# A change to a kernel

A Trainium2 kernel in raw Bass. Each change is traced through the code before it is run; then its result is given, and at the end why.

## The inputs

From the reference program:

~~~python
kernel_name = 'mk_early_fusion_d2_tok_img768_r4_ed4753'
~~~

The reference program's inputs, by name, type and shape:

~~~text
x: float32 [2, 32, 128, 128]
txt: float32 [2, 32, 192]
L0_tok_conv_w: float32 [128, 32, 8, 8]
L0_tok_conv_b: float32 [128]
L0_tok_ln1_g: float32 [2, 128]
L0_tok_ln1_b: float32 [2, 128]
L0_tok_qkv_w: float32 [2, 128, 1536]
L0_tok_out_w: float32 [2, 512, 128]
L0_tok_out_b: float32 [2, 128]
L0_tok_ln2_g: float32 [2, 128]
L0_tok_ln2_b: float32 [2, 128]
L0_tok_ff1_w: float32 [2, 128, 512]
L0_tok_ff1_b: float32 [2, 512]
L0_tok_ff2_w: float32 [2, 512, 128]
L0_tok_ff2_b: float32 [2, 128]
L0_tok_lnf_g: float32 [128]
L0_tok_lnf_b: float32 [128]
L0_tok_head_w: float32 [128, 192]
L0_tok_head_b: float32 [192]
L0_attn_w_qkv: float32 [576, 192]
L0_attn_w_proj: float32 [192, 192]
L0_attn_b_proj: float32 [192]
L0_ffn_norm_w: float32 [192]
L0_ffn_router_w: float32 [8, 192]
L0_ffn_gate_w: float32 [8, 384, 192]
L0_ffn_up_w: float32 [8, 384, 192]
L0_ffn_down_w: float32 [8, 192, 384]
L1_attn_ln1_g: float32 [8, 192]
L1_attn_ln1_b: float32 [8, 192]
L1_attn_qw: float32 [8, 12, 16, 16]
L1_attn_qb: float32 [8, 12, 16]
L1_attn_kw: float32 [8, 12, 16, 16]
L1_attn_kb: float32 [8, 12, 16]
L1_attn_vw: float32 [8, 12, 16, 16]
L1_attn_vb: float32 [8, 12, 16]
L1_attn_ln2_g: float32 [8, 192]
L1_attn_ln2_b: float32 [8, 192]
L1_attn_w1: float32 [8, 768, 192]
L1_attn_b1: float32 [8, 768]
L1_attn_w2: float32 [8, 192, 768]
L1_attn_b2: float32 [8, 192]
L1_ffn_gate_weight: float32 [8, 192]
L1_ffn_w1: float32 [8, 192, 768]
L1_ffn_b1: float32 [8, 768]
L1_ffn_w2: float32 [8, 768, 192]
L1_ffn_b2: float32 [8, 192]
~~~

## The kernel

This version passes the check below. Parts that the changes do not touch are left out, as marked.

~~~python
from contextlib import ExitStack
import numpy as np
import concourse.bass as bass
from concourse import mybir
F32 = mybir.dt.float32
F32R = mybir.dt.float32r
I32 = mybir.dt.int32
ALU = mybir.AluOpType
ACT = mybir.ActivationFunctionType
AX = mybir.AxisListType
B = 2
D = 192
CH = (128, 64)
TILE = 96
NT = 3
TILES = B * NT
TOK = NT * TILE
# ... lines 18 to 27 left out
HEADS, DH = 12, 16
E1, F1, F1C = 8, 384, 3
LAYERS, MLP, MLPC = 8, 768, 6
HALF = D // 2
# ... lines 32 to 39 left out
C_CONVB = 0
# ... lines 41 to 45 left out
P_BQ = 4
P_N = P_BQ + 4
M_B1 = 4
M_N = M_B1 + MLPC
def build(nc, a, out, stop=99):
# ... lines 51 to 55 left out
    with ctx:
        bank = ctx.enter_context(nc.psum_tensor("bank", [128, 8, 512], F32))
        ident = sb("ident", [128, 128])
# ... lines 59 to 70 left out
        xn = sb("xn", [TILE, TILES, D])
        xT = sb("xT", [128, 2, B, TOK])
# ... lines 73 to 126 left out
        def norm_apply(dve, src, dst, rows, norm):
            dve.wait_ge(rstd_ready, norm + 1)
            for i in range(TILES):
                r = rows[i % NT]
                nc.vector.tensor_scalar(dst(i), src(i), mv[0:r, i, 0:1], rstd[0:r, i:i + 1],
                                        ALU.subtract, ALU.mult).then_inc(normed, 1)
# ... lines 133 to 158 left out
        a_w = sb("a_w", [128, 2, 3 * D])
        a_proj_w = sb("a_proj_w", [128, 2, D])
        a_row = sb("a_row", [TILE, D])
        router_w = sb("router_w", [128, 2, E1])
# ... lines 163 to 165 left out
        m_cols = sb("m_cols", [128, M_N])
# ... lines 167 to 169 left out
        w1 = sb("w1", [128, 2, MLP])
        w2 = sb("w2", [128, MLPC, D])
        gate2_w = sb("gate2_w", [128, 2, E2])
# ... lines 173 to 202 left out
        txt_in = sem("txt_in")
# ... lines 204 to 231 left out
        def tokenizer_sync(sp):
# ... lines 233 to 242 left out
            for b in range(B):
                sp.dma_start(H[T_ROWS[2]:TILE, b * NT + 2, :], a["txt"][b]).then_inc(txt_in, 16)
        def tokenizer_tensor(pe):
# ... lines 246 to 259 left out
            for l in range(T_LAYERS):
# ... lines 261 to 277 left out
                for c in range(IC):
                    nc.tensor.matmul(bank[:, 4 + c, :].rearrange("p (b n) -> p b n", b=B),
                                     t_qkv_w[:, l, INNER + c * 128:INNER + (c + 1) * 128],
                                     xT[:, 0, :, 0:IMG], start=True, stop=True).then_inc(tkT_done, 1)
# ... lines 282 to 337 left out
                for c in range(FC):
                    nc.tensor.matmul(bank[:, c, :].rearrange("p (b n) -> p b n", b=B), t_ff1_w[:, l, c * 128:(c + 1) * 128],
                                     xT[:, 0, :, 0:IMG], start=True, stop=True).then_inc(tff1_done, 1)
# ... lines 341 to 360 left out
        def tokenizer_scalar(act):
            act.wait_ge(cols_in, 16)
            act.wait_ge(conv_done, 1)
            nc.scalar.activation(convT[:, :, :].rearrange("p b n -> p (b n)"), bank[:, 0, :], ACT.Identity,
                                 bias=cols[:, C_CONVB:C_CONVB + 1]).then_inc(convT_ready, 1)
            for l in range(T_LAYERS):
# ... lines 367 to 370 left out
                for i in range(TILES):
                    act.wait_ge(tv_done, l * TILES + i + 1)
                    nc.scalar.activation(tok_tile(tv, i), bank[0:T_ROWS[i % NT], i % 4, :], ACT.Copy).then_inc(tv_copied, 1)
                for b in range(B):
                    for c in range(IC):
                        act.wait_ge(tk_maxed, l * IC + c + 1)
                        nc.scalar.activation(tkT[:, c, b, :], bank[:, 4 + c, b * IMG:(b + 1) * IMG], ACT.Exp,
                                             bias=tk_max[:, c, b:b + 1],
                                             accum_out=tk_sum[:, c, b:b + 1]).then_inc(tk_exp, 1)
                for i in range(TILES):
                    act.wait_ge(tk_turned, l * TILES + i + 1)
                    nc.scalar.activation(tok_tile(tk, i), bank[0:T_ROWS[i % NT], i % 4, :], ACT.Copy).then_inc(tk_ready, 1)
                for c in range(IC):
                    act.wait_ge(tq_turned, l * IC + c + 1)
                    nc.scalar.activation(tqT[:, c, :, :].rearrange("p b n -> p (b n)"), bank[:, 4 + c, :],
                                         ACT.Copy).then_inc(tqT_ready, 1)
                for c in range(IC):
                    act.wait_ge(tatt_done, l * IC + c + 1)
                    nc.scalar.activation(tqT[:, c, :, :].rearrange("p b n -> p (b n)"), bank[:, 4 + c, :],
                                         ACT.Copy).then_inc(tatt_ready, 1)
                for c in range(FC):
                    act.wait_ge(tff1_done, l * FC + c + 1)
                    nc.scalar.activation(tqT[:, c, :, :].rearrange("p b n -> p (b n)"), bank[:, c, :], ACT.Gelu,
                                         bias=cols[:, c0 + 4 + c:c0 + 5 + c]).then_inc(tff1_act, 1)
# ... lines 395 to 397 left out
        def tokenizer_vector(dve):
# ... lines 399 to 408 left out
            for l in range(T_LAYERS):
                c0 = C_T + l * C_T_N
                norm_stats(dve, step, lambda i: tok_tile(X, i), T_ROWS, 2 * l)
                norm_apply(dve, lambda i: tok_tile(X, i), lambda i: xn[0:T_ROWS[i % NT], i, 0:DT], T_ROWS, 2 * l)
                turned_out(dve, IMG, 1, turn_base(2 * l, 0), lambda c: cols[:, c0:c0 + 1], lambda c: cols[:, c0 + 1:c0 + 2])
                for i in range(TILES):
# ... lines 415 to 418 left out
                    nc.vector.tensor_tensor(tok_tile(tq, i).rearrange("p (h d) -> p h d", h=T_HEADS), q,
                                            tq_max[0:r, i, :].unsqueeze(2).to_broadcast([r, T_HEADS, T_DH]),
                                            ALU.subtract).then_inc(tq_maxed, 1)
# ... lines 422 to 452 left out
                norm_apply(dve, lambda i: tok_tile(X, i), lambda i: xn[0:T_ROWS[i % NT], i, 0:DT], T_ROWS, 2 * l + 1)
# ... lines 454 to 466 left out
            norm_apply(dve, lambda i: tok_tile(X, i), lambda i: xn[0:T_ROWS[i % NT], i, 0:DT], T_ROWS, 2 * T_LAYERS)
# ... lines 468 to 489 left out
        gate_up_parts = lb("gate_up_parts", [128, 2, 2, 2 * F1], F32R)
        down_parts = lb("down_parts", [128, 2, F1C, D], F32R)
        m_in = lb("m_in", [TILE, TILES, D])
        m_prob = lb("m_prob", [TILE, E1, TILES])
        m_work = lb("m_work", [TILE, TILES, E1])
        m_pick = lb("m_pick", [TILE, TILES, E1])
        m_rest = lb("m_rest", [TILE, TILES, E1])
        m_p = lb("m_p", [TILE, TILES, E1])
# ... lines 498 to 500 left out
        xA_parts = lb("xA_parts", [128, 2, B, TOK], F32R)
        xB_parts = lb("xB_parts", [128, B, TOK], F32R)
        hid_parts = lb("hid_parts", [128, MLPC, B, TOK], F32R)
        layer_tensors = ExitStack()
        def rb(name, shape, dt=F32):
            return layer_tensors.enter_context(nc.sbuf_tensor(name, shape, dt))
        R = rb("R", [TILE, TILES, D])
# ... lines 508 to 513 stand in the diff
        minus_max = rb("minus_max", [TILE, NT, HEADS], F32R)
        shift_rows = rb("shift_rows", [HEADS // 2, 2, TOK], F32R)
        probs = rb("probs", [128, 4, 2, TOK])
        v_ext = rb("v_ext", [128, TILES, HEADS, 32])
        hidT = rb("hidT", [128, MLPC, TOK])
# ... lines 519 to 522 left out
        a_in = sem("a_in")
# ... lines 524 to 527 left out
        def attn_sync(sp):
            sp.dma_start(a_w[:, 0, :], a["a_w"][0:128]).then_inc(a_in, 16)
            sp.dma_start(a_w[0:64, 1, :], a["a_w"][128:D]).then_inc(a_in, 16)
            sp.dma_start(a_proj_w[:, 0, :], a["a_proj_w"][0:128]).then_inc(a_in, 16)
            sp.dma_start(a_proj_w[0:64, 1, :], a["a_proj_w"][128:D]).then_inc(a_in, 16)
            sp.dma_start(a_row[:, :], a["a_row"].to_broadcast([TILE, D])).then_inc(a_in, 16)
        def two_chunks(out_ap, lhs, rhs):
            for c in range(2):
                last = nc.tensor.matmul(out_ap, lhs(c), rhs(c), start=(c == 0), stop=(c == 1))
            return last
        def attn_tensor(pe):
            turn(pe, xn, full, 2, normed, NORM_A * TILES)
            pe.wait_ge(a_in, 80)
            pe.wait_ge(xT_ready, turn_base(TURN_A, 1))
            for m in range(2):
                for b in range(B):
                    last = two_chunks(bank[0:CH[m], 2 * m + b, 0:TOK],
                                      lambda c: a_w[:, c, m * 128:m * 128 + CH[m]],
                                      lambda c: xT[:, c, b, :])
                last.then_inc(a_q_done, 1)
            for i in range(TILES):
# ... lines 549 to 551 left out
                two_chunks(bank[0:TILE, 4 + i % 4, 0:2 * D], lambda c: xT[:, c, b, j * TILE:(j + 1) * TILE],
                           lambda c: a_w[:, c, D:3 * D]).then_inc(tv_done, 1)
            for b in range(B):
                for m in range(2):
                    n = CH[m]
# ... lines 557 to 569 left out
            for b in range(B):
                for m in range(2):
                    n = CH[m]
# ... lines 573 to 577 left out
            for i in range(TILES):
# ... lines 579 to 582 left out
                two_chunks(bank[0:TILE, i % 4, 0:D], lambda c: a_attT[0:CH[c], c, b, j * TILE:(j + 1) * TILE],
                           lambda c: a_proj_w[0:CH[c], c, :]).then_inc(tproj_done, 1)
        def attn_scalar(act):
            for m in range(2):
                act.wait_ge(a_q_done, m + 1)
                nc.scalar.activation(a_qT[0:CH[m], m, :, :], bank[0:CH[m], 2 * m:2 * m + 2, 0:TOK],
                                     ACT.Copy).then_inc(a_qT_ready, 1)
            for i in range(TILES):
                act.wait_ge(tv_done, T_TILES + i + 1)
                nc.scalar.activation(a_kv[:, i, :], bank[0:TILE, 4 + i % 4, 0:2 * D], ACT.Copy).then_inc(tv_copied, 1)
            for b in range(B):
                for m in range(2):
                    act.wait_ge(tatt_done, T_LAYERS * IC + b * 2 + m + 1)
                    nc.scalar.activation(a_attT[0:CH[m], m, b, :], bank[0:CH[m], 4 + b * 2 + m, 0:TOK],
                                         ACT.Copy).then_inc(a_att_ready, 1)
        def attn_vector(dve):
            def step(ins):
                linked(dve, ins)
            dve.wait_ge(txt_in, 16 * B)
            dve.wait_ge(x_ready, T_TILES + TILES)
            norm_stats(dve, step, lambda i: H[:, i, :], full, NORM_A)
            norm_apply(dve, lambda i: H[:, i, :], lambda i: xn[:, i, :], full, NORM_A)
            turned_out(dve, TOK, 2, turn_base(TURN_A, 0))
            dve.wait_ge(a_in, 80)
# ... lines 607 to 611 left out
            for m in range(2):
                n = CH[m]
                dve.wait_ge(a_qT_ready, m + 1)
                nc.vector.tensor_reduce(a_qsum[0:n, m, :], a_qT[0:n, m, :, :], AX.X, ALU.add, apply_absolute_value=True)
            for b in range(B):
                for m in range(2):
                    n = CH[m]
# ... lines 619 to 631 left out
        router_in = sem("router_in")
        gate_up_in = sem("gate_up_in")
        down_in = sem("down_in")
# ... lines 635 to 637 left out
        x_hi = sem("x_hi")
        x_lo = sem("x_lo")
        w_hi = sem("w_hi")
        w_lo = sem("w_lo")
# ... lines 642 to 652 left out
        def load_gate_up(sp, e):
            sp.dma_start(gate_up_w[:, 0, :], of_expert(a["gate_up_a"], e)).then_inc(gate_up_in, 16)
            for r in (0, 64):
                sp.dma_start(gate_up_w[r:r + 64, 1, :], of_expert(a["gate_up_b"], e)).then_inc(gate_up_in, 16)
        def mix_sync(sp):
            sp.dma_start(router_w[:, 0, :], a["router"][0:128]).then_inc(router_in, 16)
            sp.dma_start(router_w[0:64, 1, :], a["router"][128:D]).then_inc(router_in, 16)
            load_gate_up(sp, 0)
            sp.dma_start(down_w[:, :, :], a["down"][0]).then_inc(down_in, 16)
        def mix_sync_loop(sp):
            with sp.Fori(0, E1 - 1) as e:
                sp.wait_ge(w_lo, 2 * e + 1)
                load_gate_up(sp, e + 1)
                sp.wait_ge(w_lo, 2 * e + 2)
                sp.dma_start(down_w[:, :, :], a["down"][bass.ds(e + 1, 1)].rearrange("e p c n -> (e p) c n")).then_inc(down_in, 16)
# ... lines 668 to 679 left out
        def five_passes(out_ap, parts, columns, b):
            passes = ((parts[:, 0, 0, columns], xA_parts[:, 0, b, :]), (parts[:, 0, 0, columns], xA_parts[:, 1, b, :]),
                      (parts[:, 1, 0, columns], xA_parts[:, 0, b, :]), (parts[:, 0, 1, columns], xB_parts[:, b, :]),
                      (parts[:, 1, 1, columns], xB_parts[:, b, :]))
            for k, (w, x) in enumerate(passes):
                last = nc.tensor.matmul(out_ap, w, x, start=(k == 0), stop=(k == len(passes) - 1))
            return last
        def input_high(act, norms):
            for b in range(B):
                for c in range(2):
                    act.wait_ge(xT_ready, turn_base(TURN_A, norms) + 2 * b + c + 1)
                    nc.scalar.activation(xB_parts[:, b, :] if c else xA_parts[:, 0, b, :], xT[:, c, b, :], ACT.Copy).then_inc(x_hi, 1)
        def input_low(dve, base):
            for b in range(B):
                dve.wait_ge(x_hi, base + 2 * b + 1)
                nc.vector.tensor_tensor(xA_parts[:, 1, b, :], xT[:, 0, b, :], xA_parts[:, 0, b, :].bitcast(F32),
                                        ALU.subtract).then_inc(x_lo, 1)
                dve.wait_ge(x_hi, base + 2 * b + 2)
                nc.vector.tensor_tensor(xB_parts[64:128, b, :], xT[64:128, 1, b, :], xB_parts[64:128, b, :].bitcast(F32),
                                        ALU.subtract).then_inc(x_lo, 1)
        def mix_tensor(pe):
            turn_twice(pe, NORM_M + 1)
            pe.wait_ge(router_in, 32)
# ... lines 703 to 708 left out
            pe.wait_ge(x_lo, 4)
            with pe.Fori(0, E1) as e:
                pe.wait_ge(w_lo, 2 * e + 1)
# ... lines 712 to 722 left out
                pe.wait_ge(w_lo, 2 * e + 2)
# ... lines 724 to 738 left out
        def mix_scalar(act):
            def weights_high(e, down):
                if down:
                    act.wait_ge(down_in, e * 16 + 16)
                    nc.scalar.activation(down_parts[:, 0, :, :], down_w[:, :, :], ACT.Copy).then_inc(w_hi, 1)
                else:
                    act.wait_ge(gate_up_in, e * 48 + 48)
                    nc.scalar.activation(gate_up_parts[:, 0, :, :], gate_up_w[:, :, :], ACT.Copy).then_inc(w_hi, 1)
            def high(e, k):
                m, b = MIDS[k]
                act.wait_ge(mid_ready, e * len(MIDS) + k + 1)
                nc.scalar.activation(hid_parts[:, m, b, :], siluT[:, m % 2, b, :], ACT.Copy).then_inc(mid_hi, 1)
# ... lines 751 to 777 left out
        def softmax8(dve, step, logits, mixture, shape):
            step(nc.vector.tensor_reduce(m_one[:, :], logits, AX.X, ALU.max))
            nc.vector.tensor_tensor(m_work[:, :, :], logits, m_one[:, :].unsqueeze(2).to_broadcast(shape),
                                    ALU.subtract).then_inc(exp8_in, 1)
# ... lines 782 to 785 left out
        def mix_vector(dve):
# ... lines 787 to 789 left out
            def weights_low(e, down, quarter=None):
                raw, parts = (down_w, down_parts) if down else (gate_up_w, gate_up_parts)
                if down or quarter == 0:
                    dve.wait_ge(w_hi, 2 * e + 1 + down)
                c, n = (slice(0, F1C), slice(0, D)) if down else (quarter // 2, slice(quarter % 2 * F1, (quarter % 2 + 1) * F1))
                last = nc.vector.tensor_tensor(parts[:, 1, c, n], raw[:, c, n], parts[:, 0, c, n].bitcast(F32), ALU.subtract)
                if down or quarter == 3:
                    last.then_inc(w_lo, 1)
            def low(e, k):
                m, b = MIDS[k]
                dve.wait_ge(mid_hi, e * len(MIDS) + k + 1)
                nc.vector.tensor_tensor(hid_parts[:, F1C + m, b, :], siluT[:, m % 2, b, :], hid_parts[:, m, b, :].bitcast(F32),
                                        ALU.subtract).then_inc(mid_lo, 1)
# ... lines 803 to 827 left out
            norm_apply(dve, lambda i: m_in[:, i, :], lambda i: xn[:, i, :], full, NORM_M + 1)
            for b in range(B):
                for c in range(2):
                    dve.wait_ge(turned, turn_base(TURN_A, 1) + 2 * b + c + 1)
                    nc.vector.tensor_scalar(xT[:, c, b, :], bank[:, 4 + 2 * b + c, 0:TOK], cols[:, C_NORMW + c:C_NORMW + c + 1],
                                            None, ALU.mult).then_inc(xT_ready, 1)
            input_low(dve, 0)
# ... lines 835 to 839 left out
            softmax8(dve, step, bank[0:TILE, 6, 0:TILES * E1].rearrange("p (i e) -> p i e", e=E1), 1, shape)
# ... lines 841 to 854 left out
            with dve.Fori(0, E1 - 1) as e:
                run(e, False)
            run(E1 - 1, True)
            dve.wait_ge(m_added, E1 * TILES)
        def pair(name):
            return [sem(f"{name}{b}") for b in range(B)]
        l_qkv_in = sem("l_qkv_in")
        l_pvec_in = sem("l_pvec_in")
        l_mvec_in = sem("l_mvec_in")
        w1_in = sem("w1_in")
        w2_in = sem("w2_in")
# ... lines 866 to 875 left out
        xT_up = pair("xT_up")
# ... lines 877 to 894 left out
        up_done1 = pair("up_done1")
# ... lines 896 to 900 left out
        ROWS = NT * GROUPS
        QK_UNITS = 4
        PARTS = 3
        STEPS = QUADS * NT
# ... lines 905 to 910 stand in the diff
            def norm(self, b, n, second): pass
            def apply(self, b, n, second): pass
            def turn(self, b, n, second): pass
            def weight_parts(self, n): pass
            def input_parts(self, b, n): pass
            def query(self, b, n, u): pass
            def split(self, b, n, u): pass
            def stack(self, b, n, c): pass
            def values(self, b, n, j): pass
            def row(self, b, n, u): pass
            def shift(self, b, n, c): pass
            def scores(self, b, n, k): pass
            def exps(self, b, n, k): pass
            def weigh(self, b, n, k): pass
# ... lines 925 to 930 stand in the diff
            def load_mlp(self, n): pass
        def project(s, b, n):
            s.norm(b, n, 0)
            s.apply(b, n, 0)
# ... lines 935 to 944 left out
                s.values(b, n, j)
        def mlp(s, b, n):
            s.turn_back(b, n, QUADS - 1)
            s.merge(b, n, QUADS - 1)
# ... lines 949 to 954 stand in the diff
                s.down(b, n, k)
        def half(s, b, n, mlp_of, project_of):
            o = 1 - b
            for u in range(ROWS):
# ... lines 959 to 964 stand in the diff
                    if u == MERGE_AT + 1:
                        s.merge(o, mlp_of, QUADS - 1)
                        s.norm(o, mlp_of, 1)
                    if u == APPLY_AT:
# ... lines 969 to 974 stand in the diff
                        s.down(o, mlp_of, u - DOWN_AT)
            s.shift(b, n, 1)
            if mlp_of is not None:
                for k in range(ROWS - DOWN_AT, DOWNS):
                    s.down(o, mlp_of, k)
# ... lines 980 to 1020 left out
        def end(s):
            half(s, 1, LAYERS - 1, LAYERS - 1, None)
            mlp(s, 1, LAYERS - 1)
        def one(name, n):
            t = a[name][bass.ds(n, 1)] if not isinstance(n, int) else a[name][n:n + 1]
# ... lines 1026 to 1032 stand in the diff
            sp.dma_start(l_qkv_w[0:HALF, :, :].rearrange("p c n -> p (c n)"), one("qkv", n)).then_inc(l_qkv_in, 16)
        def load_project_vectors(sp, n):
            sp.dma_start(p_cols[:, :], one("p_cols", n)).then_inc(l_pvec_in, 16)
            sp.dma_start(p_row[:, :], one("p_row", n).to_broadcast([TILE, D])).then_inc(l_pvec_in, 16)
        def load_mlp_vectors(sp, n):
            sp.dma_start(m_cols[:, :], one("m_cols", n)).then_inc(l_mvec_in, 16)
            sp.dma_start(m_row[:, :], one("m_row", n).to_broadcast([TILE, D])).then_inc(l_mvec_in, 16)
        def layers_sync(sp):
# ... lines 1041 to 1043 left out
            load_w1(sp, 0)
            load_w2(sp, 0)
        def layers_sync_loop(sp):
            class Sync(Steps):
                def stack(self, b, n, c):
# ... lines 1049 to 1051 left out
                    picks = (slice(0, 3, 2), slice(0, 4, 3), slice(1, 3))
                    for part, pick in enumerate(picks):
                        heads = slice(c * HEADS // 2, (c + 1) * HEADS // 2)
                        sp.dma_start(qk_stack[DH * part:DH * (part + 1), b, heads, :, :].bitcast(F32),
                                     qk_parts[:, c, pick, :].bitcast(F32)).then_inc(stacked[b], 16)
                def shift(self, b, n, c):
                    sp.wait_ge(shift_copied[b], 2 * n + c + 1)
# ... lines 1059 to 1071 stand in the diff
                    sp.wait_ge(down_done1[1], n * NT + NT)
                    load_w2(sp, n + 1)
            s = Sync()
# ... lines 1075 to 1092 stand in the diff
                def turn(self, b, n, second):
                    chunks = CH if second else (HALF, HALF)
                    for j in range(NT):
                        pe.wait_ge(l_normed[b], (2 * n + second) * NT + j + 1)
                        for c in range(2):
# ... lines 1098 to 1103 stand in the diff
                    c, which = divmod(u, 2)
                    if which == 0:
                        pe.wait_ge(p_ready[b], P_READY[b] * n + P_WEIGHTS[b] + 3 + c)
                    if u >= 2:
                        pe.wait_ge(lo_ready[b], n * QK_UNITS + u - 1)
                    for w, x in ((0, 0), (0, 1), (1, 0)):
                        last = nc.tensor.matmul(bank[0:HALF, SIDE + which, 0:TOK],
# ... lines 1111 to 1113 left out
                def values(self, b, n, j):
# ... lines 1115 to 1118 left out
                    for c in range(2):
                        last = nc.tensor.matmul(bank[0:TILE, SIDE + j % 2, c * HALF:(c + 1) * HALF],
# ... lines 1121 to 1171 left out
                def turn_back(self, b, n, o):
                    pe.wait_ge(o_copied[b], n * QUADS + o + 1)
                    for j in range(NT):
                        last = nc.tensor.transpose(bank[0:TILE, 4 + o % 2, j * 128:(j + 1) * 128],
                                                   oT[:, o % 2, j * TILE:(j + 1) * TILE], ident[:, :])
# ... lines 1177 to 1188 stand in the diff
                        pe.wait_ge(w2_in, n * 16 + 16)
                        pe.wait_ge(gelu_ready[b], n * MLPC + MLPC)
                    if k == 4:
                        pe.wait_ge(r_ready[b], n * NT + 1)
                    for c in range(second * MLPC // 2, (second + 1) * MLPC // 2):
                        last = nc.tensor.matmul(bank[0:TILE, SIDE + j % 2, 0:D], hidT[:, c, j * TILE:(j + 1) * TILE], w2[:, c, :],
                                                start=(c == 0), stop=(c == MLPC - 1))
                    if second:
# ... lines 1197 to 1200 left out
            with pe.Fori(0, LAYERS - 1) as n:
                body(s, n)
            end(s)
        def layers_scalar(act):
            class Scalar(Steps):
                def turn(self, b, n, second):
# ... lines 1207 to 1216 stand in the diff
                def input_parts(self, b, n):
                    for c in range(2):
                        act.wait_ge(p_ready[b], P_READY[b] * n + P_WEIGHTS[b] + c + 1)
                        nc.scalar.activation(pT_parts[0:HALF, 0, c, :], pT[0:HALF, c, :], ACT.Copy).then_inc(p_high[b], 1)
                def split(self, b, n, u):
                    c, which = divmod(u, 2)
                    act.wait_ge(qk_done[b], n * QK_UNITS + u + 1)
                    nc.scalar.activation(qk_parts[:, c, 2 * which, :], bank[0:HALF, SIDE + which, 0:TOK], ACT.Identity,
                                         bias=p_cols[0:HALF, P_BQ + u:P_BQ + u + 1]).then_inc(hi_ready[b], 1)
                def shift(self, b, n, c):
                    act.wait_ge(shift_turned[b], 2 * n + c + 1)
                    nc.scalar.activation(shift_rows[:, c, :], bank[0:HEADS // 2, 5, 0:TOK], ACT.Copy).then_inc(shift_copied[b], 1)
                def exps(self, b, n, k):
                    for u in (2 * k, 2 * k + 1):
# ... lines 1231 to 1233 left out
                        nc.scalar.activation(probs[0:TILE, u % 4, :, :], bank[0:TILE, 2 * (u % 2):2 * (u % 2) + 2, 0:TOK], ACT.Exp,
                                             scale=float(DH) ** -0.5).then_inc(probs_ready[b], 1)
                def up(self, b, n, m):
                    if m == 0:
                        act.wait_ge(l_mvec_in, n * 32 + 32)
                    act.wait_ge(up_done1[b], n * MLPC + m + 1)
                    nc.scalar.activation(hidT[:, m, :], bank[:, SIDE + m % 2, 0:TOK], ACT.Gelu,
                                         bias=m_cols[:, M_B1 + m:M_B1 + m + 1]).then_inc(gelu_ready[b], 1)
# ... lines 1242 to 1244 left out
            with act.Fori(0, LAYERS - 1) as n:
                body(s, n)
            end(s)
        def layers_pool(pool):
            class Pool(Steps):
                def norm(self, b, n, second):
                    t = slice(b * NT, (b + 1) * NT)
                    k = 2 * n + second + 1
# ... lines 1253 to 1256 left out
                def turn(self, b, n, second):
                    if second:
                        pool.wait_ge(l_mvec_in, n * 32 + 32)
# ... lines 1260 to 1285 left out
            with pool.Fori(0, LAYERS - 1) as n:
                body(s, n)
            end(s)
        def layers_vector(dve):
            class Vector(Steps):
                def norm(self, b, n, second):
# ... lines 1292 to 1298 left out
                def apply(self, b, n, second):
                    dve.wait_ge(l_rstd[b], 2 * n + second + 1)
                    for i in range(b * NT, (b + 1) * NT):
                        nc.vector.tensor_scalar(xn[:, i, :], R[:, i, :], mv[:, i, 0:1], rstd[:, i:i + 1],
                                                ALU.subtract, ALU.mult).then_inc(l_normed[b], 1)
                def turn(self, b, n, second):
                    if not second:
                        dve.wait_ge(l_pvec_in, n * 32 + 32)
                        for c in range(2):
                            dve.wait_ge(l_turned[b], 4 * n + c + 1)
                            nc.vector.tensor_scalar(pT[0:HALF, c, :], bank[0:HALF, SIDE + c, 0:TOK], p_cols[0:HALF, c:c + 1],
                                                    p_cols[0:HALF, 2 + c:3 + c], ALU.mult, ALU.add).then_inc(p_ready[b], 1)
                def weight_parts(self, n):
                    dve.wait_ge(p_high[0], P_HIGH[0] * n + 1)
                    nc.vector.tensor_tensor(qk_w_parts[:, 1, :, :], l_qkv_w[:, :, 0:2 * HALF],
                                            qk_w_parts[:, 0, :, :].bitcast(F32), ALU.subtract).then_inc(p_ready[0], 1)
                def input_parts(self, b, n):
                    for c in range(2):
# ... lines 1317 to 1322 stand in the diff
                    hi, lo = 2 * which, 2 * which + 1
                    nc.vector.scalar_tensor_tensor(qk_parts[:, c, lo, :], bank[0:HALF, SIDE + which, 0:TOK],
                                                   p_cols[0:HALF, P_BQ + u:P_BQ + u + 1], qk_parts[:, c, hi, :].bitcast(F32),
                                                   ALU.add, ALU.subtract).then_inc(lo_ready[b], 1)
                def values(self, b, n, j):
                    dve.wait_ge(v_done[b], n * NT + j + 1)
                    nc.vector.tensor_tensor(v_ext[0:TILE, b * NT + j, :, 0:DH],
                                            bank[0:TILE, SIDE + j % 2, 0:D].rearrange("p (h d) -> p h d", d=DH),
# ... lines 1331 to 1349 left out
                def down(self, b, n, k):
                    j, second = divmod(k, 2)
                    if not second:
# ... lines 1353 to 1356 left out
                    nc.vector.tensor_tensor(R[:, b * NT + j, :], R[:, b * NT + j, :], bank[0:TILE, SIDE + j % 2, 0:D],
# ... lines 1358 to 1364 left out
            nc.vector.tensor_copy(ident_r[:, :], ident[0:TILE, 0:TILE])
# ... lines 1366 to 1369 left out
            with dve.Fori(0, LAYERS - 1) as n:
                s.step, counted = loop_linker(dve, layer_link, n * LINKS)
                body(s, n)
            assert counted[0] == LINKS, counted
# ... lines 1374 to 1398 left out
        g_in = sem("g_in")
# ... lines 1400 to 1404 left out
        gate_ready = sem("gate_ready")
        gate_turned = sem("gate_turned")
        gateT_ready = sem("gateT_ready")
        hid2_hi = sem("hid2_hi")
# ... lines 1409 to 1415 stand in the diff
        def mix2_sync(sp):
            sp.dma_start(gate2_w[:, 0, :], a["gate2"][0:128]).then_inc(g_in, 16)
            sp.dma_start(gate2_w[0:64, 1, :], a["gate2"][128:D]).then_inc(g_in, 16)
            sp.dma_start(b2_rows[:, :], a["mix_b2"]).then_inc(g_in, 16)
            sp.dma_start(b1_cols[:, :, :], a["mix_b1"]).then_inc(g_in, 16)
            sp.dma_start(digits[:, :, :], a["digits"].to_broadcast([TILE, DIGITS, TRIES])).then_inc(g_in, 16)
# ... lines 1422 to 1426 left out
        def mix2_tensor(pe):
            turn_twice(pe, NORM_E)
            pe.wait_ge(g_in, 80)
            pe.wait_ge(xT_ready, turn_base(TURN_A, 3))
            for i in range(TILES):
                b, j = divmod(i, NT)
                last = two_chunks(bank[0:TILE, 0, i * E2:(i + 1) * E2], lambda c: xT[:, c, b, j * TILE:(j + 1) * TILE],
                                  lambda c: gate2_w[:, c, :])
# ... lines 1435 to 1444 left out
            for i in range(TILES):
                last = nc.tensor.transpose(bank[0:E2, i // NT, (i % NT) * TILE:(i % NT + 1) * TILE], s_gate[:, :, i],
                                           ident[0:TILE, 0:TILE])
# ... lines 1448 to 1453 left out
            with pe.Fori(0, E2) as e:
                pe.wait_ge(w_lo, e * 2 + W_BASE + 1)
                for m in range(H2C):
# ... lines 1457 to 1460 left out
                    for b in range(B):
                        last = five_passes(bank[:, 2 * (m % 4) + b, 0:TOK], up2_parts, slice(m * 128, (m + 1) * 128), b)
                    last.then_inc(up2_done, 1)
                pe.wait_ge(w_lo, e * 2 + W_BASE + 2)
                for i in range(TILES):
                    b, j = divmod(i, NT)
                    tokens = slice(j * TILE, (j + 1) * TILE)
# ... lines 1468 to 1478 left out
                    last.then_inc(down2_done, 1)
        def mix2_scalar(act):
            def weights_high(e, down):
                if down:
# ... lines 1483 to 1489 stand in the diff
                if m in VECTOR_HIGH:
                    return
                act.wait_ge(act2_ready, e * len(HIDS) + k + 1)
                nc.scalar.activation(hid_parts[:, m, b, :], mid2[:, m % RING2, b, :], ACT.Copy).then_inc(hid2_hi, 1)
            def run(e, last):
# ... lines 1495 to 1497 left out
                for m in range(H2C):
# ... lines 1499 to 1503 left out
                    bias = b1_cols[:, e, m:m + 1] if last else b1_cols[:, bass.ds(e, 1), m:m + 1].rearrange("p e m -> p (e m)")
                    for b in (slice(0, B),) if m < H2C - 1 else (slice(0, 1), slice(1, B)):
                        nc.scalar.activation(mid2[:, m % RING2, b, :], bank[:, 2 * (m % 4) + b.start:2 * (m % 4) + b.stop, 0:TOK],
                                             ACT.Gelu_apprx_tanh, bias=bias).then_inc(act2_ready, 1)
# ... lines 1508 to 1516 left out
            act.wait_ge(g_in, 80)
# ... lines 1518 to 1522 left out
        def mix2_vector(dve):
# ... lines 1524 to 1526 left out
            def weights_low(e, down, quarter=None):
                raw, parts = (w2, down2_parts) if down else (w1, up2_parts)
                if down or quarter == 0:
                    dve.wait_ge(w_hi, e * 2 + W_BASE + 1 + down)
                half = H2 // 2
                c, n = (slice(0, H2C), slice(0, D)) if down else (quarter // 2, slice(quarter % 2 * half, (quarter % 2 + 1) * half))
                last = nc.vector.tensor_tensor(parts[:, 1, c, n], raw[:, c, n], parts[:, 0, c, n].bitcast(F32), ALU.subtract)
                if down or quarter == 3:
                    last.then_inc(w_lo, 1)
# ... lines 1536 to 1539 left out
            def run(e, last):
                own, _ = loop_linker(dve, layer_link, e * len(VECTOR_HIGH) + LINKS * (LAYERS - 1))
                weights_low(e, True)
                highs = 0
                for k, (m, b) in enumerate(HIDS):
# ... lines 1545 to 1550 left out
                    nc.vector.tensor_tensor(hid2_low[:, m, b, :], mid2[:, m % RING2, b, :], hid_parts[:, m, b, :].bitcast(F32),
                                            ALU.subtract).then_inc(hid2_lo, 1)
# ... lines 1553 to 1558 left out
            norm_apply(dve, lambda i: H[:, i, :], lambda i: xn[:, i, :], full, NORM_E)
            for b in range(B):
                for c in range(2):
                    dve.wait_ge(turned, turn_base(TURN_A, 2) + 2 * b + c + 1)
                    nc.vector.tensor_copy(xT[:, c, b, :], bank[:, 4 + 2 * b + c, 0:TOK]).then_inc(xT_ready, 1)
            for quarter in range(4):
# ... lines 1565 to 1571 stand in the diff
            step(nc.vector.memset(s_least[:, :], 0.0))
            score = s_score[:, :, :].rearrange("p e i -> p (e i)")
            markf = s_mark[:, :, :].rearrange("p e i -> p (e i)")
            above = s_above[:, :, :].rearrange("p e i -> p (e i)")
# ... lines 1576 to 1595 left out
            step(nc.vector.tensor_tensor(rank, rank, gate, ALU.subtract))
# ... lines 1597 to 1603 left out
                add(0, i, ones[0:TILE, 0:1])
            with dve.Fori(0, E2 - 1) as e:
                run(e, False)
            run(E2 - 1, True)
            dve.wait_ge(y_added, (E2 + 1) * TILES)
# ... lines 1609 to 1615 stand in the diff
                sp.dma_start(out[b].rearrange("(j p) d -> p j d", p=TILE), H[:, b * NT:(b + 1) * NT, :]).then_inc(stored, 16)
            sp.wait_ge(stored, 16 * B)
        @block.sync
        def _(sp):
            sp.dma_start(cols[:, :], a["cols"]).then_inc(cols_in, 16)
# ... lines 1621 to 1628 left out
                layers_sync_loop(sp)
            if stop > 4:
                mix2_store(sp)
            else:
# ... lines 1633 to 1639 stand in the diff
            nc.gpsimd.memset(minus_half[:, :], -0.5)
            nc.gpsimd.memset(eps5[:, :], 1e-5)
            nc.gpsimd.memset(eps6[:, :], 1e-6)
            nc.gpsimd.memset(ident[:, :], 0.0)
# ... lines 1644 to 1648 left out
            nc.gpsimd.affine_select(out=ident[:, :], in_=ident[:, :], compare_op=ALU.not_equal, fill=1.0, base=0,
# ... lines 1650 to 1663 left out
            nc.gpsimd.iota(rank8[:, 0, :], pattern=[[-1, E1]], base=E1, channel_multiplier=0,
# ... lines 1665 to 1709 left out
def layout(x):
    f = lambda n: np.asarray(x[n])
    rows = lambda m, n=128: np.ascontiguousarray(m.reshape(-1, n, m.shape[-1]).transpose(1, 0, 2))
    col = lambda v: np.pad(v.reshape(-1, 1), ((0, 128 - v.size), (0, 0)))
    cut = lambda v: [col(v[k:k + 128]) for k in range(0, v.size, 128)]
# ... lines 1715 to 1723 left out
    p["t_rows"] = np.concatenate([v for l in range(T_LAYERS) for v in (f("L0_tok_out_b")[l], f("L0_tok_ff2_b")[l])]
                                 + [f("L0_tok_head_b")])[None]
    p["txt"] = f("txt")
    c = cut(f("L0_tok_conv_b"))
    for l in range(T_LAYERS):
        for n in ("ln1_g", "ln1_b", "ln2_g", "ln2_b", "ff1_b"):
            c += cut(f("L0_tok_" + n)[l])
    c += cut(f("L0_tok_lnf_g")) + cut(f("L0_tok_lnf_b"))
    norm_w = f("L0_ffn_norm_w")
    c += [col(norm_w[:128]), col(np.tile(norm_w[128:], 2))]
    p["cols"] = np.concatenate(c, 1)
    p["a_w"] = f("L0_attn_w_qkv").T
# ... lines 1736 to 1738 left out
    gu = np.concatenate([f("L0_ffn_gate_w").transpose(0, 2, 1), f("L0_ffn_up_w").transpose(0, 2, 1)], 2)
    p["gate_up_a"], p["gate_up_b"] = gu[:, :128], gu[:, 128:]
    p["down"] = f("L0_ffn_down_w").transpose(0, 2, 1).reshape(E1, F1C, 128, D).transpose(0, 2, 1, 3)
    blocks = np.zeros((LAYERS, HALF, 2, 3, HALF), np.float32)
    for h in range(HEADS):
        c, g = divmod(h, GROUPS)
        for which, n in enumerate("qkv"):
            to = slice(DH * g, DH * (g + 1)) if n == "v" else slice(g, None, GROUPS)
            blocks[:, DH * g:DH * (g + 1), c, which, to] = f(f"L1_attn_{n}w")[:, h].transpose(0, 2, 1)
    p["qkv"] = blocks.reshape(LAYERS, HALF, -1)
    half = lambda v: [col(v[k:k + HALF]) for k in range(0, v.size, HALF)]
# ... lines 1750 to 1756 stand in the diff
    second = np.concatenate([f("L1_attn_w2").transpose(0, 2, 1), f("L1_ffn_w2")])
    p["w1_a"], p["w1_b"] = first[:, :128], first[:, 128:]
    p["w2"] = second.reshape(LAYERS + E2, MLPC, 128, D).transpose(0, 2, 1, 3).reshape(LAYERS + E2, 128, MLPC * D)
    p["digits"] = (np.arange(TRIES, dtype=np.int32)[None, None] << (3 * np.arange(DIGITS - 1, -1, -1, dtype=np.int32))[None, :, None])
# ... lines 1761 to 1763 left out
    return {n: np.ascontiguousarray(v) for n, v in p.items()}
# ... lines 1765 to 1774 left out
~~~

## The check

Each version is built for the chip and then run in the instruction-level simulator with its race detector on. The run must end, and the outputs must be finite and agree with the reference within bounds. A version can fail by a data race, a semaphore race, a deadlock, NaN or inf, wrong values, a read of memory that it has not written, or a refusal by the build. The simulator fills memory that was never written with NaN and refuses most reads of bytes that still belong to an earlier tile. The race detector takes semaphore waits and drains, with what follows from them, as order. Queue order serves between TensorE's matmuls and transposes, except in the row-tile case below; on another engine it does not order a compute instruction's write after an earlier compute instruction's read, whatever the distance. It also counts as data races, when nothing orders them, two engines on one PSUM bank and 32-partition quadrant, reads included; two matmuls from different row tiles of one tiling mode into one bank and quadrant; and two Pool instructions in which different Q7 cores both read or both write the same 16 partitions, the cores being counted from each operand's start partition. A wait on an engine's compute instruction covers its earlier compute instructions. Most reads of SBUF or PSUM bytes last written under another tensor's name are refused, padding included.

## Change 1, to the kernel above

~~~diff
--- before.py
+++ after.py
@@ -508,6 +508,8 @@
         ident_r = rb("ident_r", [TILE, TILE], F32R)
         pT = rb("pT", [128, 2, TOK])
         pT_parts = rb("pT_parts", [128, 2, 2, TOK], F32R)
+        assert 2 * F1 == MLP
+        up_parts = gate_up_parts
         qk_w_parts = rb("qk_w_parts", [128, 2, 2, 2 * HALF], F32R)
         qk_parts = rb("qk_parts", [HALF, 2, 4, TOK], F32R)
         qk_stack = rb("qk_stack", [128, B, HEADS, 2, TOK], F32R)
@@ -905,6 +907,9 @@
         UNITS = 2 * STEPS
         MERGE_AT, APPLY_AT, UP_AT, FIRST_SHIFT, DOWN_AT = 0, 3, 6, 9, 13
         QUERY_AT = 3
+        W1_AT = 13
+        W_LAYERS = 2 * E1
+        X_LAYERS = 2 * B
         DOWNS = 2 * NT
         SIDE = 6
         class Steps:
@@ -925,6 +930,8 @@
             def collect(self, b, n, o): pass
             def turn_back(self, b, n, o): pass
             def merge(self, b, n, o): pass
+            def w1_parts(self, n): pass
+            def mlp_parts(self, b, n): pass
             def up(self, b, n, m): pass
             def down(self, b, n, k): pass
             def load_project(self, n): pass
@@ -949,6 +956,7 @@
             s.norm(b, n, 1)
             s.apply(b, n, 1)
             s.turn(b, n, 1)
+            s.mlp_parts(b, n)
             for m in range(MLPC):
                 s.up(b, n, m)
             for k in range(DOWNS):
@@ -959,6 +967,8 @@
                 s.row(b, n, u)
                 if u == FIRST_SHIFT:
                     s.shift(b, n, 0)
+                if b == 0 and u == W1_AT:
+                    s.w1_parts(n)
                 if mlp_of is not None:
                     if u == MERGE_AT:
                         s.turn_back(o, mlp_of, QUADS - 1)
@@ -969,6 +979,8 @@
                         s.apply(o, mlp_of, 1)
                     if u == APPLY_AT + 1:
                         s.turn(o, mlp_of, 1)
+                    if u == UP_AT - 1:
+                        s.mlp_parts(o, mlp_of)
                     if UP_AT <= u < UP_AT + MLPC:
                         s.up(o, mlp_of, u - UP_AT)
                     if DOWN_AT <= u < DOWN_AT + DOWNS:
@@ -1026,7 +1038,8 @@
             return t.rearrange("e p n -> (e p) n")
         def load_w1(sp, n):
             sp.dma_start(w1[:, 0, :], one("w1_a", n)).then_inc(w1_in, 16)
-            sp.dma_start(w1[0:64, 1, :], one("w1_b", n)).then_inc(w1_in, 16)
+            for r in (0, 64):
+                sp.dma_start(w1[r:r + 64, 1, :], one("w1_b", n)).then_inc(w1_in, 16)
         def load_w2(sp, n):
             sp.dma_start(w2[:, :, :].rearrange("p c n -> p (c n)"), one("w2", n)).then_inc(w2_in, 16)
         def load_qkv(sp, n):
@@ -1059,13 +1072,13 @@
                     sp.dma_start(qk_stack[SHIFT_ROW:SHIFT_ROW + 1, b, c * HEADS // 2:(c + 1) * HEADS // 2, 0, :].bitcast(F32),
                                  shift_rows[:, c, :].bitcast(F32)).then_inc(shift_in[b][c], 16)
                 def load_project(self, n):
+                    sp.wait_ge(w_lo, W_LAYERS + n + 1)
+                    load_w1(sp, n + 1)
                     sp.wait_ge(v_done[1], n * NT + NT)
                     load_qkv(sp, n + 1)
                     sp.wait_ge(v_ready[1], n * NT + NT)
                     load_project_vectors(sp, n + 1)
                 def load_mlp(self, n):
-                    sp.wait_ge(up_done1[1], n * MLPC + MLPC)
-                    load_w1(sp, n + 1)
                     sp.wait_ge(gelu_ready[1], n * MLPC + MLPC)
                     sp.wait_ge(r_biased[1], n + 1)
                     load_mlp_vectors(sp, n + 1)
@@ -1075,18 +1088,16 @@
             begin(s)
             with sp.Fori(0, LAYERS - 1) as n:
                 body(s, n)
+            n = LAYERS - 1
+            sp.wait_ge(w_lo, W_LAYERS + n + 1)
+            load_w1(sp, n + 1)
             end(s)
-            n = LAYERS - 1
-            sp.wait_ge(up_done1[1], n * MLPC + MLPC)
-            load_w1(sp, n + 1)
             sp.wait_ge(down_done1[1], n * NT + NT)
             load_w2(sp, n + 1)
-            sp.dma_start(w1[64:128, 1, :], a["w1_b"][n + 1]).then_inc(w1_in, 16)
             with sp.Fori(0, E2 - 1) as e:
-                sp.wait_ge(w_lo, e * 2 + 2 * E1 + 1)
+                sp.wait_ge(w_lo, e * 2 + W_LAYERS + LAYERS + 1)
                 load_w1(sp, e + LAYERS + 1)
-                sp.dma_start(w1[64:128, 1, :], one("w1_b", e + LAYERS + 1)).then_inc(w1_in, 16)
-                sp.wait_ge(w_lo, e * 2 + 2 * E1 + 2)
+                sp.wait_ge(w_lo, e * 2 + W_LAYERS + LAYERS + 2)
                 load_w2(sp, e + LAYERS + 1)
         def layers_tensor(pe):
             class Tensor(Steps):
@@ -1098,6 +1109,9 @@
                             last = nc.tensor.transpose(bank[0:chunks[c], SIDE + c, j * TILE:(j + 1) * TILE],
                                                        xn[:, b * NT + j, c * chunks[0]:c * chunks[0] + chunks[c]],
                                                        ident[0:TILE, 0:TILE])
+                            if second and c == 1:
+                                last = nc.tensor.matmul(bank[64:128, SIDE + c, j * TILE:(j + 1) * TILE], xn[:, b * NT + j, 128:D],
+                                                        ident[0:TILE, 0:TILE], start=True, stop=True)
                             if j == NT - 1:
                                 last.then_inc(l_turned[b], 1)
                 def query(self, b, n, u):
@@ -1177,12 +1191,11 @@
                     last.then_inc(o_turned[b], 1)
                 def up(self, b, n, m):
                     if m == 0:
-                        pe.wait_ge(w1_in, n * 32 + 32)
-                        pe.wait_ge(xT_up[b], 2 * n + 2)
+                        pe.wait_ge(w_lo, W_LAYERS + n + 1)
+                        pe.wait_ge(x_lo, X_LAYERS + 2 * B * n + 2 * b + 2)
                     if m >= 2:
                         pe.wait_ge(gelu_ready[b], n * MLPC + m - 1)
-                    two_chunks(bank[:, SIDE + m % 2, 0:TOK], lambda c: w1[:, c, m * 128:(m + 1) * 128],
-                               lambda c: xT[:, c, b, :]).then_inc(up_done1[b], 1)
+                    five_passes(bank[:, SIDE + m % 2, 0:TOK], up_parts, slice(m * 128, (m + 1) * 128), b).then_inc(up_done1[b], 1)
                 def down(self, b, n, k):
                     j, second = divmod(k, 2)
                     if k == 0:
@@ -1207,10 +1220,17 @@
                     if second:
                         act.wait_ge(l_mvec_in, n * 32 + 32)
                         for c in range(2):
-                            r = CH[c]
                             act.wait_ge(l_turned[b], 4 * n + 2 + c + 1)
-                            nc.scalar.activation(xT[0:r, c, b, :], bank[0:r, SIDE + c, 0:TOK], ACT.Identity,
-                                                 scale=m_cols[0:r, c:c + 1], bias=m_cols[0:r, 2 + c:3 + c]).then_inc(xT_up[b], 1)
+                            nc.scalar.activation(xT[:, c, b, :], bank[:, SIDE + c, 0:TOK], ACT.Identity,
+                                                 scale=m_cols[:, c:c + 1], bias=m_cols[:, 2 + c:3 + c]).then_inc(xT_up[b], 1)
+                def w1_parts(self, n):
+                    act.wait_ge(w1_in, n * 48 + 48)
+                    nc.scalar.activation(up_parts[:, 0, :, :], w1[:, :, :], ACT.Copy).then_inc(w_hi, 1)
+                def mlp_parts(self, b, n):
+                    for c in range(2):
+                        act.wait_ge(xT_up[b], 2 * n + c + 1)
+                        nc.scalar.activation(xB_parts[:, b, :] if c else xA_parts[:, 0, b, :], xT[:, c, b, :],
+                                             ACT.Copy).then_inc(x_hi, 1)
                 def weight_parts(self, n):
                     act.wait_ge(l_qkv_in, n * 16 + 16)
                     nc.scalar.activation(qk_w_parts[:, 0, :, :], l_qkv_w[:, :, 0:2 * HALF], ACT.Copy).then_inc(p_high[0], 1)
@@ -1317,6 +1337,18 @@
                         dve.wait_ge(p_high[b], P_HIGH[b] * n + P_WEIGHTS[b] + c + 1)
                         nc.vector.tensor_tensor(pT_parts[0:HALF, 1, c, :], pT[0:HALF, c, :],
                                                 pT_parts[0:HALF, 0, c, :].bitcast(F32), ALU.subtract).then_inc(p_ready[b], 1)
+                def w1_parts(self, n):
+                    dve.wait_ge(w_hi, W_LAYERS + n + 1)
+                    nc.vector.tensor_tensor(up_parts[:, 1, :, :], w1[:, :, :], up_parts[:, 0, :, :].bitcast(F32),
+                                            ALU.subtract).then_inc(w_lo, 1)
+                def mlp_parts(self, b, n):
+                    parts = X_LAYERS + 2 * B * n + 2 * b
+                    dve.wait_ge(x_hi, parts + 1)
+                    nc.vector.tensor_tensor(xA_parts[:, 1, b, :], xT[:, 0, b, :], xA_parts[:, 0, b, :].bitcast(F32),
+                                            ALU.subtract).then_inc(x_lo, 1)
+                    dve.wait_ge(x_hi, parts + 2)
+                    nc.vector.tensor_tensor(xB_parts[64:128, b, :], xT[64:128, 1, b, :], xB_parts[64:128, b, :].bitcast(F32),
+                                            ALU.subtract).then_inc(x_lo, 1)
                 def split(self, b, n, u):
                     c, which = divmod(u, 2)
                     dve.wait_ge(hi_ready[b], n * QK_UNITS + u + 1)
@@ -1409,7 +1441,7 @@
         hid2_lo = sem("hid2_lo")
         y_added = sem("y_added")
         HIDS = [(m, slice(0, B)) for m in range(H2C - 1)] + [(H2C - 1, slice(b, b + 1)) for b in range(B)]
-        W_BASE = 2 * E1
+        W_BASE = W_LAYERS + LAYERS
         RING2 = 4
         TILE_BANKS = (4, 5, 6, 7, 2, 3)
         VECTOR_HIGH = (1, 3)
@@ -1483,7 +1515,7 @@
                     act.wait_ge(w2_in, (e + LAYERS) * 16 + 16)
                     nc.scalar.activation(down2_parts[:, 0, :, :], w2[:, :, :], ACT.Copy).then_inc(w_hi, 1)
                 else:
-                    act.wait_ge(w1_in, e * 48 + LAYERS * 32 + 48)
+                    act.wait_ge(w1_in, e * 48 + LAYERS * 48 + 48)
                     nc.scalar.activation(up2_parts[:, 0, :, :], w1[:, :, :], ACT.Copy).then_inc(w_hi, 1)
             def high(e, k):
                 m, b = HIDS[k]
@@ -1565,7 +1597,7 @@
                 weights_low(0, False, quarter)
             dve.wait_ge(g_logits, 1)
             softmax8(dve, step, bank[0:TILE, 0, 0:TILES * E2].rearrange("p (i e) -> p i e", e=E2), 2, shape)
-            input_low(dve, 4)
+            input_low(dve, X_LAYERS + 2 * B * LAYERS)
             step(nc.vector.tensor_copy(s_score[:, :, :].rearrange("p e i -> p i e"), m_p[:, :, :]))
             nc.vector.memset(s_zero[:, :], 0.0)
             nc.vector.memset(s_count[:, :], 0.0)
@@ -1609,7 +1641,7 @@
         later.close()
         block = ctx.enter_context(nc.Block())
         def dbg(sp):
-            for q, v in ((txt_in, 32), (g_in, 80), (router_in, 32), (gate_up_in, 48), (down_in, 16), (a_in, 80), (l_qkv_in, 16), (l_pvec_in, 32), (l_mvec_in, 32), (w1_in, 32), (w2_in, 16)):
+            for q, v in ((txt_in, 32), (g_in, 80), (router_in, 32), (gate_up_in, 48), (down_in, 16), (a_in, 80), (l_qkv_in, 16), (l_pvec_in, 32), (l_mvec_in, 32), (w1_in, 48), (w2_in, 16)):
                 sp.wait_ge(q, v)
             sp.wait_ge({1: x_ready, 2: x_attn, 3: m_added, 4: h_layers}[stop], {1: T_TILES + TILES, 2: T_TILES + TILES, 3: TILES * E1, 4: 1}[stop])
             for b in range(B):
@@ -1633,7 +1665,7 @@
                 dbg(sp)
         @block.gpsimd
         def _(pool):
-            for w in (a_w, router_w, w1, gate2_w):
+            for w in (a_w, router_w, gate2_w):
                 nc.gpsimd.memset(w[64:128, 1, :], 0.0)
             nc.gpsimd.memset(xT[64:128, 1, :, :], 0.0).then_inc(pool_const, 1)
             pool.wait_ge(pool_const, 1)
@@ -1750,7 +1782,8 @@
     apart = lambda l: [col(f(f"L1_attn_{n}b")[l, GROUPS * c:GROUPS * (c + 1)].T.reshape(-1)) for c in range(2) for n in "qk"]
     per_layer = lambda of: np.stack([np.concatenate(of(l), 1) for l in range(LAYERS)])
     p["p_cols"] = per_layer(lambda l: half(f("L1_attn_ln1_g")[l]) + half(f("L1_attn_ln1_b")[l]) + apart(l))
-    p["m_cols"] = per_layer(lambda l: [c for n in ("ln2_g", "ln2_b", "b1") for c in cut(f("L1_attn_" + n)[l])])
+    p["m_cols"] = per_layer(lambda l: [c for n in ("ln2_g", "ln2_b") for v in (f("L1_attn_" + n)[l],)
+                                       for c in (col(v[:128]), col(np.tile(v[128:], 2)))] + cut(f("L1_attn_b1")[l]))
     p["p_row"] = f("L1_attn_vb").reshape(LAYERS, 1, D)
     p["m_row"] = f("L1_attn_b2").reshape(LAYERS, 1, D)
     first = np.concatenate([f("L1_attn_w1").transpose(0, 2, 1), f("L1_ffn_w1")])
~~~

### Trace

1. The hunks in order.
 - `up_parts = gate_up_parts`: an alias of a `lb` tensor [128,2,2,768] F32R, no new space.
 - Constants `W1_AT=13`, `W_LAYERS=16`, `X_LAYERS=4`; new steps `w1_parts`, `mlp_parts`.
 - `mlp`/`half`: `mlp_parts` after `turn`, `w1_parts(n)` in the b=0 half at u=13.
 - `load_w1`: three DMAs, 48 per layer, second rows duplicated on 64:128.
 - Sync: `load_w1(n+1)` moves to `load_project`, behind `w_lo`.
 - Tensor `turn`: an added matmul into `bank[64:128, SIDE+1]`; `up`: `five_passes`.
 - Scalar: `xT` on 128 rows; `w_hi`, `x_hi` increments. Vector: `w_lo`, `x_lo` increments.
 - `W_BASE=24`, mix2 bases, `dbg`, the dropped memset of `w1`, `m_cols` tiled.

2. Arithmetic of `five_passes`. With c=0 the high and low of rows 0..127 give hi·hi, hi·lo, lo·hi. With c=1, `xB_parts` holds hi in 0:64 and lo in 64:128, against `parts[:,0,1]` with the weights duplicated: w_hi·x_hi + w_hi·x_lo. The last pass `parts[:,1,1]` gives w_lo·x_hi + w_lo·x_lo. So the sum over K=128 needs xT[64:128,1] equal to xT[0:64,1]. The new matmul computes `xn[:, ..., 128:D]` transposed times ident into partitions 64..127, and `m_cols` tiles g and b there. The values are right.

3. Is the added matmul legal? Stationary is `xn` [96, 64], moving is ident [96,96], output [64,96] starting at partition 64, a column tile. fp32 operands, `start=True`: this clears has_written over bank 7, partitions 64–127; each j writes disjoint columns and nothing accumulates, so data survive. The transpose beside it writes bank 7 partitions 0..63. Row tile: K=96 from partition 0 for both, so the row tile is the same. The older `turn_twice` evidently fills `bank[:, 4+2b+c]` on 128 rows in the same way, since the passing code reads all 128. `last` is the matmul, and `l_turned` rides on it; a wait on it covers the transpose. Accuracy: fp32 matmul with identity gives the value.

4. Bank 7 ownership. Its previous user at the `turn` with second=1: partitions 64:128 of SIDE+1 may still be read. `turn` runs after waits on `l_normed`, the same as before; the earlier transposes already write 0..63 of bank 7 and 128 rows of bank 6. Is there a previous reader of rows 64..127 not ordered by what orders rows 0..63? In the layers, readers are whole instructions from partition 0 (`split` 0:96, `values` 0:96, `down` 0:96, `turn` into `pT` 0:96 and into `xT` 128 rows, gelu 128 rows), so any that touch 64.. also touch quadrant 0, and the order that serves the transpose serves the matmul. Closed.

5. `xT` write on ScalarE, rows 64:128 of c=1: previous readers. Before, up's matmul read xT; now readers are ScalarE `mlp_parts`, VectorE `mlp_parts`. WAR: next layer's write of `xT[:,c,b,:]` by ScalarE versus VectorE's read in layer n. Chain: VectorE x_lo → PE `up` → `up_done1` → ScalarE gelu wait → later ScalarE write. Ordered. ScalarE's own read of xT before ScalarE's own write a layer later: ACT waits on `up_done1`, reached through x_lo, which VectorE issued after `x_hi`. Ordered by semaphore. The first write: earlier readers in mix are PE, VectorE and ScalarE, long finished by m_added chains, and `xT` c=1 rows 64:128 were written by VectorE and read by `input_low`; x_lo ≥4 then PE and the expert output to VectorE and on to R, norms, l_turned. Ordered.

6. `xA_parts`/`xB_parts` reuse: per b. ScalarE writes hi at layer n+1; PE's layer n reads finished since gelu waited `up_done1` to m=5. VectorE's write of lo comes after x_hi. VectorE `xB_parts[64:128]` in place, after ScalarE's write. VectorE read at n versus ScalarE write at n+1: via x_lo, PE, ACT. PE's last mix read: PE matmuls of expert 7 precede everything by `m_added`. Fine.

7. x_hi counts. The order of halves: which b comes first? `half(b=0, n, mlp_of, project_of)` runs `mlp_parts(1, mlp_of)`, and `half(1,n,n,...)` runs `mlp_parts(0,n)`; body order is partly left out, but `end` is `half(1,7,7,None)`, then `mlp(1,7)`. So b=0 of layer n, then b=1 of layer n: bases 4+4n+2b. For n=0: b=0 waits 5,6; b=1 waits 7,8. PE waits x_lo 6, 8. mix2: `input_low(dve, 4+32=36)`; 8·4=32 plus 4 agrees. PE's printed code in mix2 has no `x_lo` wait. Before, x_lo would be 4 after the mix and 8 after mix2's; a wait of `x_lo, 8` there would now be met early. 8. The printed transposes of `s_gate` stand earlier on the PE queue than mix2's `five_passes`, and `s_gate` derives from VectorE work placed after `input_low`. A wait on that covers the x_lo writes. One engine alone increments x_lo, so a lower threshold makes no semaphore race.

9. `up_parts` reuse. `w1_parts(n)` runs at u=13 of half(0,n), after that half's `up(1,n-1,m)` at u=6..11. ACT's gelu at u=11 waits `up_done1[1]` for m=5, so PE has finished reading layer n-1 before ACT overwrites `[:,0]`; VectorE writes `[:,1]` only after w_hi 16+n+1. ROWS is 18 (3×6), so u=13 exists, and it stands outside the `mlp_of` test, so layer 0 gets it too. First PE use, `up(0,0)`, waits w_lo 17; mix leaves 16. Middle n=3: 20. Last: 24, equal to W_BASE.

10. `w1` loads: layer n waits 48n+48. The next load waits w_lo 16+n+1, after VectorE's read, itself after w_hi, so ACT's read is covered. mix2's e=0 waits 384+48 = 432 = 9 loads; e=7: 768 = 16 loads. Only one group of three is in flight, so the full count means all landed. The dropped memset concerned w1[64:128,1], now filled by DMA before its read.

11. Deadlock on the sync queue? `load_project(n)` now first waits for w_lo of layer n, a product of u=13 in half(0,n). Its old first wait, `v_done[1]` of layer n, belongs to a projection carried in that same half. VectorE's w1_parts needs w_hi, and ACT needs w1_in 48(n+1), loaded a layer earlier; layer 0's load is in `layers_sync`. Neither needs `shift` c=1, issued after the u loop. Before `end`, w_lo 24 comes from half(0,7), already in the body. The exact call point of `load_project` is left out, but no printed dependency closes a cycle.

12. PSUM order for `up` m=0: PE waited xT_up, so ACT had read banks 6 and 7. Now x_lo, after x_hi +2, after xT_up 2n+2: still covered. m=1 into bank 7 likewise. `five_passes` opens with start at k=0 and closes at k=4, one group per bank; N=288 fits 512.

13. Operands: the VectorE subtract reads SBUF inputs both at partition 64, or both at 0, so no quadrant mix of the kind the Trainium skill's VectorE page warns about. ACT writes F32R copies as the mix phase does. `m_cols` width: 4+6 = 10 = M_N. The ACT bias index `M_B1+m` starts at 4, unchanged.

14. `load_mlp` lost its `up_done1` wait, but `gelu_ready[1]` 6n+6 follows the ups, and m_cols' readers on ACT (xT affine, gelu) precede it. mix2's VectorE write of xT comes after `x_hi` waits on ACT's reads.

15. Weighing: all counts agree (w_hi, w_lo 24; x_hi, x_lo 36; w1_in 48 per load), and every reuse of `up_parts`, `xA_parts` and `xT` follows a chain. The riskiest access is ACT's overwrite of `up_parts[:,0]` at u=13, closed by `act.wait_ge(up_done1[b], n * MLPC + m + 1)`. The remaining doubt lies in left-out lines around `load_project` and the mix2 PE waits. The forecast is a pass.

Verdict before the run: it passes the check (chance of passing: 83 in 100).

### Result

The version passed the check.

## Why change 1 passed

A near version failed with a data race:

~~~text
RaceCondition: Single-core race (core 0)
WRITE(w1) without proper synchronization with prior op WRITE(w1) which is Pool instruction #7, but this WRITE is only synchronized with Pool instructions through #4. The current op is SDMA packets on HWDGE queue of SP (qSPDynamicHW) engines 0,1,2,3,4,5,6,7,8,9,10,11,12,13,14,15 (#32 on engine 0).
Prior Instruction I-306 :  PL Memset out=[dt.float32@w1_set+99072:[[1536, 64], [1, 768]]] mode=Const constant=0 
[cut]
~~~

From that version to this one:

~~~diff
--- before.py
+++ after.py
@@ -1666,5 +1666,5 @@
         @block.gpsimd
         def _(pool):
-            for w in (a_w, router_w, w1, gate2_w):
+            for w in (a_w, router_w, gate2_w):
                 nc.gpsimd.memset(w[64:128, 1, :], 0.0)
             nc.gpsimd.memset(xT[64:128, 1, :, :], 0.0).then_inc(pool_const, 1)
~~~

The place where the near version broke is `w1[64:128, 1, :]`. The change gives `load_w1` a loop, `for r in (0, 64):`, so the first load, issued from `layers_sync`, already writes the upper rows. In the kernel before the change that load wrote only rows 0:64 of `w1[:, 1, :]`. The upper rows got their DMA after the layer loop, far behind the Pool memset in the dependency chain.

The near version kept `w1` in `for w in (a_w, router_w, w1, gate2_w):`. Its message names a Pool memset at offset 99072 = 64·1536 + 768, which is partition 64, c=1, of 64 rows by 768: exactly `w1[64:128, 1, :]`. The other write is an SP DMA ordered with Pool only through instruction #4, while the memset is #7. It is most likely the r=64 DMA of the first `load_w1`. The rule, two writes with no wait between them, comes from the message and the check's text.

This version's `for w in (a_w, router_w, gate2_w):` removes the memset. Nothing is then read unwritten: `act.wait_ge(w1_in, n * 48 + 48)` waits for all three DMAs. Later loads sit behind `w_lo` waits: `sp.wait_ge(w_lo, W_LAYERS + n + 1)` up to the ninth load, and `sp.wait_ge(w_lo, e * 2 + W_LAYERS + LAYERS + 1)` after it.

On a chip. No chip run of this version is shown, and a pass in the simulator leaves that open.

The trace in hindsight. The forecast was right. Step 10 touched the deciding place: the dropped memset "concerned w1[64:128,1], now filled by DMA before its read". That settles the read, but it does not say that keeping the memset would race with the first load's new upper-row DMA; step 15 names the overwrite of `up_parts` as riskiest instead. Recounted, 24, 36, 48 per load, 432 and 768 all hold. Step 3's `turn_twice` remark, step 8's order through `s_gate`, and step 11's call point and projection placement rested on left-out lines. The pass settles, for the simulator, the doubts about `load_project` and the mix2 waits.

To carry over. When a DMA that used to fill part of a buffer is widened to rows which another engine zeroes at start-up, check that the memset is gone or that a wait orders it before the first such DMA.
